# A change to a kernel

A Trainium2 kernel in raw Bass. Each change is traced through the code before it is run; then its result is given, and at the end why.

## The inputs

From the reference program:

~~~python
kernel_name = 'mk_xattn_ffn_d1_seqx_r4_d2e700'
~~~

The reference program's inputs, by name, type and shape:

~~~text
x: float32 [4, 512, 256]
ctx_1024: float32 [4, 64, 256]
L0_xattn_Wq: float32 [256, 256]
L0_xattn_bq: float32 [256]
L0_xattn_Wk: float32 [256, 256]
L0_xattn_bk: float32 [256]
L0_xattn_Wv: float32 [256, 256]
L0_xattn_bv: float32 [256]
L0_xattn_We: float32 [256, 256]
L0_xattn_be: float32 [256]
L0_ffn_router_w: float32 [256, 8]
L0_ffn_router_b: float32 [8]
L0_ffn_expert_up: float32 [8, 1024, 256]
L0_ffn_expert_down: float32 [8, 256, 1024]
~~~

## The kernel

This version passes the check below. Parts that the changes do not touch are left out, as marked.

~~~python
from contextlib import ExitStack
import concourse.bass as bass
from concourse import mybir
from concourse.alu_op_type import AluOpType as ALU
F32 = mybir.dt.float32
F32R = mybir.dt.float32r
BF16 = mybir.dt.bfloat16
I32 = mybir.dt.int32
U32 = mybir.dt.uint32
ACT = mybir.ActivationFunctionType
AX_X = mybir.AxisListType.X
P = 128
B, L, D = 4, 512, 256
S, H, HE = 64, 16, 16
NE, FF, TOPK = 8, 1024, 2
T = B * L
# ... lines 17 to 19 left out
KF = FF // P
MINT = 2
NT = T * TOPK // P + MINT * (NE - TOPK)
NU = NT // 2
# ... lines 24 to 75 left out
def build(nc, x, ctx_t, ctx_t2, wq, wk, wv, we, bqk, bv, be, router_w, router_b, up, down, const, out, rows):
    with ExitStack() as ctx:
        def sb(name, shape, dt=F32):
            return ctx.enter_context(nc.sbuf_tensor(name, shape, dt))
# ... lines 80 to 84 left out
        def c(name):
            a, b = CONST[name]
            return cst[:, a:b]
        sel_r = sb("sel_r", [P, 8, P], F32R)
        feat_r = sb("feat_r", [P, KD, P], F32R)
        zero_r = sb("zero_r", [P, P], F32R)
        upper_bf = sb("upper_bf", [P, P], BF16)
        ones_bf = sb("ones_bf", [P, P], BF16)
# ... lines 93 to 145 left out
        seen_bf = sb("seen_bf", [P, NE], BF16)
# ... lines 147 to 154 left out
        ntile, tend, tbeg, units, uend, ubeg, odd, alone, mix = (
            sb(n, [P, NE]) for n in ("ntile", "tend", "tbeg", "units", "uend", "ubeg", "odd", "alone", "mix"))
        big = sb("big", [P, NE, COLS - 1])
# ... lines 158 to 167 stand in the diff
        w_i, pool_i, split_i, te_i, tbase_i = (tab[i:i + 1, :] for i in range(5))
        nu_i = tab[5:6, 0:1]
        raw01 = sb("raw01", [P, 2, 1024])
        up_w = sb("up_w", [P, 2, 2, KD, FF], F32R)
        dn_w = sb("dn_w", [P, 2, KF, 2, D], F32R)
# ... lines 173 to 179 stand in the diff
                   (ctxT2[:, :, :, :].rearrange("p k b s -> p (k b s)")[:, 0:2 * XROW],
                    v_all[:, :, :].rearrange("p b n -> p (b n)")[:, 0:2 * XROW])]
        h_early = prob[:, :, :].rearrange("p i l -> p (i l)")
        he_h, he_l = (part[:, 0:2 * KF * P] for part in (hh, hl))
        raw = xall[:, :, :].rearrange("p t d -> p (t d)")
        y = [part.rearrange("p (t d) -> p t d", d=D) for part in
# ... lines 186 to 188 left out
        hT_h, hT_l = (part[:, :].rearrange("p (m l) -> p m l", m=KF) for part in (hh, hl))
# ... lines 190 to 192 left out
        bankA = ps("bankA", [P, 2, 512])
        bankC = ps("bankC", [P, 4, 512])
        bankD = ps("bankD", [P, 2, 512])
        bankB0, bankB1, bankM = bankC[:, 3, :], bankD[:, 0, :], bankD[:, 1, :]
# ... lines 197 to 202 left out
        v_se, v_less, v_xe, v_he, p_tot, p_xe, p_ue, p_de, a_xe, a_ge, a_ye = (
            sem(n) for n in "v_se v_less v_xe v_he p_tot p_xe p_ue p_de a_xe a_ge a_ye".split())
        v_table = sem("v_table")
        d_gather0, d_gather = sem("d_gather0"), sem("d_gather")
        d_add = sem("d_add")
        a_const, a_wsplit, a_k, a_v, a_xT, a_q, a_nmT, a_exp = (
            sem(n) for n in "a_const a_wsplit a_k a_v a_xT a_q a_nmT a_exp".split())
        a_av, a_den, a_rdT, a_at, a_x2T, a_ex, a_lgT, a_w01 = (
            sem(n) for n in "a_av a_den a_rdT a_at a_x2T a_ex a_lgT a_w01".split())
        a_fxT, a_gelu, a_whi = (
            sem(n) for n in "a_fxT a_gelu a_whi".split())
# ... lines 214 to 219 left out
        v_seen, v_comb, v_mbf, v_mtot, v_pos, v_key, v_hot, v_put = (
            sem(n) for n in "v_seen v_comb v_mbf v_mtot v_pos v_key v_hot v_put".split())
        v_pack, v_tab, v_slot, v_done, v_fxT, v_gate, v_fhT, v_y = (
            sem(n) for n in "v_pack v_tab v_slot v_done v_fxT v_gate v_fhT v_y".split())
# ... lines 224 to 229 left out
        p_kv, p_xT, p_q, p_s, p_nmT, p_sT, p_av, p_denT = (
            sem(n) for n in "p_kv p_xT p_q p_s p_nmT p_sT p_av p_denT".split())
        p_rdT, p_bc, p_proj, p_x2T, p_lg, p_pos, p_map, p_lgT = (
            sem(n) for n in "p_rdT p_bc p_proj p_x2T p_lg p_pos p_map p_lgT".split())
        p_fin, p_tab, p_fxT, p_up, p_dn0, p_dn = (
            sem(n) for n in "p_fin p_tab p_fxT p_up p_dn0 p_dn".split())
        block = ctx.enter_context(nc.Block())
        @block.sync
        def _(sp):
# ... lines 239 to 256 left out
            sp.dma_start(bv_b[:, :], bv.rearrange("(a n) -> a n", a=1).broadcast_to([P, D])).then_inc(d_w, 16)
            sp.dma_start(be_b[:, :], be.rearrange("(a n) -> a n", a=1).broadcast_to([64, D])).then_inc(d_w, 16)
            sp.dma_start(rb[:, :], router_b.rearrange("(a n) -> a n", a=1).broadcast_to([P, NE])).then_inc(d_w, 16)
            sp.wait_ge(g_zero, 2)
            zeros = zero_r[:, :].bitcast(F32)
            zeros_d = zeros.rearrange("p (a n) -> p a n", a=1).broadcast_to([P, KD, P])
            sp.dma_start(rows[T:T + P, 0:D].rearrange("p (a n) -> p a n", a=KD), zeros_d).then_inc(d_zero, 16)
            sp.dma_start(rows[T:T + P, D:XROW], zeros[:, 0:NE]).then_inc(d_zero, 16)
            sp.dma_start(rows[T - L:T, :].rearrange("(p t) (a n) -> p (t a) n", p=P, n=88),
                         zeros[:, 0:88].rearrange("p (a n) -> p a n", a=1).broadcast_to([P, 3 * LT, 88])).then_inc(d_zero, 16)
            sp.dma_start(out[T:T + P, :].rearrange("p (a n) -> p a n", a=KD), zeros_d).then_inc(d_zero, 16)
            def load01(i):
                if not (isinstance(i, int) and i == 0):
                    sp.wait_ge(v_w01, 2 * i)
                sp.dma_start(raw01[:, 0, :], up[bass.ds(i, 1)].rearrange("a p n -> (a p) n")).then_inc(d_raw01, 16)
                sp.dma_start(raw01[:, 1, :], down[bass.ds(i, 1)].rearrange("a p n -> (a p) n")).then_inc(d_raw01, 16)
            def store(g):
                sp.wait_ge(v_x1, 2 * g + 2)
                sp.dma_start(out[bass.ds(g * L, L), :].rearrange("(t p) d -> p t d", p=P),
                             xall[:, bass.ds(g * LT, LT), :]).then_inc(d_x1, 16)
# ... lines 277 to 296 left out
        def _(pool):
            g = nc.gpsimd
            g.memset(rw[:, :, :], 0.0).then_inc(g_rw, 1)
            g.memset(prime[:, 3:4], 0.0).then_inc(g_zero, 1)
            g.memset(zero_r[:, :].bitcast(F32), 0.0).then_inc(g_zero, 1)
# ... lines 302 to 310 left out
            def key_blocks(b):
# ... lines 312 to 315 left out
                for part, src in ((kbd_h, kT_h), (kbd_l, kT_l)):
                    for k in range(KD):
                        cols = src[:, k, bass.ds(b * S, S)].rearrange("p (a s) -> p a s", a=1)
                        g.tensor_tensor(part[:, k, :, :], cols.broadcast_to([P, 8, S]),
                                        c("head").rearrange("p (h a) -> p h a", a=1).broadcast_to([P, 8, S]),
                                        ALU.mult).then_inc(g_kbd, 1)
            def value_blocks(b):
# ... lines 323 to 328 left out
                g.tensor_tensor(vbd[:, :, :].rearrange("p j (h e) -> p j h e", h=2),
                                v_b[:, :].rearrange("p (j h e) -> p j h e", h=2, e=HE),
                                c("densel")[:, 0:2].rearrange("p (a h b) -> p a h b", a=1, b=1)
                                .broadcast_to([P, 8, 2, HE]), ALU.mult).then_inc(g_vbd, 1)
# ... lines 333 to 341 left out
            def settle(n=2):
                g.tensor_tensor(prime[0:1, n:n + 1], prime[0:1, 3:4], prime[0:1, 3:4], ALU.add)
# ... lines 344 to 371 left out
            def give(ring, t):
                n = 3 * ring + t
                g.indirect_dma_start(out, bass.IndirectOffsetOnAxis(idx_s[:, n:n + 1], 0), y[ring][:, t, :], None,
                                     bounds_check=T + P - 1, compute_op=ALU.add).then_inc(d_add, 16)
            def pool_word(u):
                return pool.value_load(pool_i[:, bass.ds(u, 1)], min_val=0, max_val=256 * (MAPC - 2) - 1)
            def gather(u, ring):
                word = pool_word(u)
                g.tensor_copy(idx_g[:, 3 * ring:3 * ring + 3], slot[:, bass.ds(word // 256, 3)]).then_inc(g_gi, 1)
                pool.wait_ge(g_gi, u + 1)
                pool.wait_ge(v_gate, u)
                settle()
                fetch(ring, 0).then_inc(d_gather, 16)
                fetch(ring, 1).then_inc(d_gather, 16)
                with pool.If(word // 2 % 2 > 0):
                    fetch(ring, 2).then_inc(d_gather, 16)
            def add(u, ring):
                word = pool_word(u)
                base = word // 4 % 64
                g.tensor_copy(idx_s[:, 3 * ring:3 * ring + 3], slot[:, bass.ds(word // 256, 3)]).then_inc(g_si, 1)
                with pool.If(nu > u + 1):
                    gather(u + 2, ring)
                pool.wait_ge(g_si, u + 1)
# ... lines 395 to 407 stand in the diff
                fetch(0, t).then_inc(d_gather0, 16)
            add_early(0, 1)
            pool.wait_ge(v_tab, 1)
            nu = pool.value_load(nu_i, min_val=NE, max_val=NU)
# ... lines 412 to 414 left out
            with pool.Fori(0, NU // 2) as i:
                u = 2 * i
                with pool.If(nu > u):
                    add(u, 0)
                    with pool.If(nu > u + 1):
                        add(u + 1, 1)
        @block.scalar
        def _(act):
            a = nc.scalar
            def attention_constants():
                act.wait_ge(d_const, 16)
                a.activation(upper_bf[:, :], c("upper"), ACT.Identity).then_inc(a_const, 1)
                a.activation(ones_bf[:, :], c("ones"), ACT.Identity).then_inc(a_const, 1)
# ... lines 428 to 445 left out
            def x_high(b, n):
                bank = bankA[:, 1, :] if isinstance(b, int) and b == 0 and n else bankB1
                act.wait_ge(p_xT, 2 * b + n + 1)
                a.activation(xnT_h[:, :, n * 256:(n + 1) * 256].rearrange("p k (t l) -> p t k l", t=2),
                     bank[:, :].rearrange("p (t k l) -> p t k l", t=2, k=KD), ACT.Identity).then_inc(a_xT, 1)
# ... lines 451 to 455 left out
            def max_turn(b):
                act.wait_ge(p_nmT, b + 1)
                a.activation(nmxT[:, :], bankC[:, 2, :], ACT.Identity).then_inc(a_nmT, 1)
            def exps(b, js):
                for j in js:
# ... lines 461 to 465 left out
                    a.activation(prob[:, j % 4, :], bankC[:, j % 3, :], ACT.Exp, scale=SCALE).then_inc(a_exp, 1)
# ... lines 467 to 472 left out
            def rden_turn(b):
                act.wait_ge(p_rdT, b + 1)
                a.activation(rdT[:, :], bankA[:, 1, :], ACT.Identity).then_inc(a_rdT, 1)
# ... lines 476 to 490 left out
            def high01(i):
                act.wait_ge(d_raw01, 32 * (i + 1))
                a.activation(up_flat[:, 0, bass.ds(i, 1), :], raw01[:, 0:1, :], ACT.Identity).then_inc(a_w01, 1)
# ... lines 494 to 512 left out
            values(1)
            max_turn(0)
            act.wait_ge(v_wsplit, 2)
# ... lines 516 to 524 stand in the diff
                q_high(i)
                rden_turn(i - 1)
                att_high(i - 1)
# ... lines 528 to 533 left out
                if i + 1 < B:
                    x_high(i + 1, 0)
# ... lines 536 to 543 left out
            def x_high_early(e, bank):
                act.wait_ge(p_xe, e + 1)
                a.activation(xnT_h[:, e, :], bank, ACT.Identity).then_inc(a_xe, 1)
            def gelu_early(e, b):
# ... lines 548 to 550 left out
                a.activation(h_early[:, o], bankC[:, b % 2, :], ACT.Gelu).then_inc(a_ge, 1)
            def result_early(e):
                act.wait_ge(p_de, e + 1)
                for t in range(2):
                    a.activation(xn[:, 2 * e + t, :], bankC[:, 2, t * D:(t + 1) * D], ACT.Identity,
                                 scale=x_early[e][:, t, D + e:D + e + 1]).then_inc(a_ye, 1)
# ... lines 557 to 566 left out
            for b in range(4):
                gelu_early(1, b)
            def x_high_f(u):
# ... lines 570 to 578 stand in the diff
                    bank = bankC[:, 2 * (q % 2):2 * (q % 2) + 2, 0:n * P]
                    a.activation(hT_h[:, 2 * q:2 * q + 2, 0:n * P], bank, ACT.Gelu)
                    a.activation(hbuf[q][:, :, 0:n * P], bank, ACT.Gelu).then_inc(a_gelu, 1)
            def weights_high(other, nraw, half):
                act.wait_ge(d_rawd if half else d_rawu, 64 * nraw)
                for n in range(2):
                    if half:
                        a.activation(dn_w[:, bass.ds(other, 1), 4 * n:4 * n + 4, 0, :].rearrange("p a c n -> p (a c) n"),
                             raw[:, 2048 + n * 1024:2048 + (n + 1) * 1024].rearrange("p (c n) -> p c n", c=4), ACT.Identity)\
                                 .then_inc(a_whi, 1)
                    else:
                        a.activation(up_w[:, 0, bass.ds(other, 1), n, :], raw[:, n * FF:(n + 1) * FF], ACT.Identity)\
                            .then_inc(a_whi, 1)
            act.wait_ge(v_tab, 1)
            nu = act.value_load(nu_i, min_val=NE, max_val=NU)
            def unit(u):
                word = act.value_load(split_i[:, bass.ds(u, 1)], min_val=0, max_val=255)
# ... lines 596 to 611 left out
        def _(dve):
            v = nc.vector
            v.memset(seen[:, :], 0.0).then_inc(v_seen, 1)
            v.memset(seen_bf[:, :], 0.0).then_inc(v_seen, 1)
# ... lines 616 to 618 left out
            v.memset(less_r[:, :].bitcast(F32), 0.0).then_inc(v_less, 1)
            v.memset(more_r[:, :].bitcast(F32), 0.0).then_inc(v_less, 1)
            v.memset(one_r[32:33, :].bitcast(F32), 1.0).then_inc(v_one, 1)
            v.memset(be_r[64:P, :].bitcast(F32), 0.0).then_inc(v_one, 1)
            def settle(n):
                v.memset(prime[:, n:n + 1], 0.0)
# ... lines 625 to 633 left out
            def norm1(b):
# ... lines 635 to 639 left out
                for k in range(LT):
                    tt = b * LT + k
                    v.tensor_scalar(xn[:, k, :], xall[:, bass.ds(tt, 1), :].rearrange("p a d -> p (a d)"),
                                        mv1[:, bass.ds(tt, 1), 0], rstd1[:, bass.ds(tt, 1)],
                                        ALU.subtract, ALU.mult).then_inc(v_xn, 1)
            def x_low(b, n):
                bank = bankA[:, 1, :] if isinstance(b, int) and b == 0 and n else bankB1
# ... lines 647 to 672 left out
            def rden_split(b):
                dve.wait_ge(p_denT, b + 1)
                dv = bankA[:, 0, :].rearrange("p (t i r) -> p t i r", t=LT, i=4)[:, :, :, 0:4]
                v.reciprocal(rden[:, :, :, :], dv).then_inc(v_rden, 1)
                dve.wait_ge(v_rden, b + 1)
                hi = rdm[:, :, 0:H].rearrange("p t (i r) -> p t i r", i=4)
                lo = rdm[:, :, H:2 * H].rearrange("p t (i r) -> p t i r", i=4)
                v.tensor_copy(hi.bitcast(F32R), rden[:, :, :, :]).then_inc(v_rdh, 1)
                dve.wait_ge(v_rdh, b + 1)
                v.tensor_tensor(lo.bitcast(F32R), rden[:, :, :, :], hi, ALU.subtract).then_inc(v_rdl, 1)
            def att(b):
                for k in range(KD):
                    dve.wait_ge(a_av, KD * b + k + 1)
                    dve.wait_ge(p_bc, KD * b + k + 1)
                    v.tensor_tensor(av[:, k, :], bankA[:, k, :], av[:, k, :], ALU.mult).then_inc(v_att, 1)
# ... lines 688 to 692 left out
            def low01(i):
                dve.wait_ge(d_raw01, 32 * (i + 1))
                dve.wait_ge(a_w01, 2 * (i + 1))
                v.tensor_tensor(up_flat[:, 1, bass.ds(i, 1), :], raw01[:, 0:1, :],
                                up_flat[:, 0, bass.ds(i, 1), :].bitcast(F32), ALU.subtract).then_inc(v_w01, 1)
                v.tensor_tensor(dn_flat[:, bass.ds(4 * i, 4), 1, :],
                                raw01[:, 1, :].rearrange("p (c n) -> p c n", c=4),
                                dn_flat[:, bass.ds(4 * i, 4), 0, :].bitcast(F32), ALU.subtract).then_inc(v_w01, 1)
            up_flat = up_w[:, :, :, :, :].rearrange("p h b k n -> p h (b k) n")
            dn_flat = dn_w[:, :, :, :, :].rearrange("p b k h n -> p (b k) h n")
            def residual_norm2(b):
# ... lines 704 to 722 left out
                for k in range(LT):
                    dve.wait_ge(g_rstd2, 2 * b + k // 2 + 1)
                    v.tensor_scalar(xr[:, k, 0:D], xall[:, bass.ds(b * LT + k, 1), :].rearrange("p a d -> p (a d)"),
                                    mv2[:, k, 0:1], rstd2[:, k:k + 1], ALU.subtract, ALU.mult).then_inc(v_xn2, 1)
# ... lines 727 to 737 left out
            def router(b):
# ... lines 739 to 743 left out
                v.tensor_tensor(pr[:, :, :], ex[:, :, :], bc3(lrec[:, :], NE), ALU.mult).then_inc(v_pr, 1)
# ... lines 745 to 752 left out
            def chosen(b):
# ... lines 754 to 764 left out
                v.tensor_tensor(xr[:, :, D:XROW], pr[:, :, :], msum[:, :, :], ALU.mult).then_inc(v_comb, 1)
            def count(b):
                v.tensor_reduce(mtot[:, :], msum[:, :, :].rearrange("p t e -> p e t"), AX_X, ALU.add)\
                    .then_inc(v_mtot, 1)
                dve.wait_ge(v_mtot, b + 1)
                dve.wait_ge(p_pos, b + 1)
                v.tensor_tensor(seen[:, :], seen[:, :], mtot[:, :], ALU.add).then_inc(v_seen, 1)
                dve.wait_ge(v_seen, 2 * b + 3)
                v.tensor_copy(seen_bf[:, :], seen[:, :]).then_inc(v_seen, 1)
            def own_counts(b, counts):
                dve.wait_ge(p_pos, b + 1)
                v.tensor_tensor(pk[:, :, :, :], mk[:, :, :, :],
                                    counts[:, 0:LT * NE].rearrange("p (a t e) -> p a t e", a=1, t=LT)
                                    .broadcast_to([P, TOPK, LT, NE]), ALU.mult).then_inc(v_pos, 1)
            def ranks(b):
                dve.wait_ge(v_pos, 4 * b + 1)
                v.tensor_reduce(rank[:, :], pk[:, :, :, :].rearrange("p k t e -> p (k t) e"), AX_X, ALU.add)\
                    .then_inc(v_pos, 1)
                dve.wait_ge(v_pos, 4 * b + 2)
                v.tensor_tensor(cmp[:, :, :], bc3(rank[:, :], COLS - 1),
                                    c("step").rearrange("p (a n) -> p a n", a=1).broadcast_to([P, TOPK * LT, COLS - 1]),
                                    ALU.is_ge).then_inc(v_pos, 1)
                dve.wait_ge(v_pos, 4 * b + 3)
                v.tensor_reduce(ltile[:, :], cmp[:, :, :], AX_X, ALU.add).then_inc(v_pos, 1)
                dve.wait_ge(v_pos, 4 * b + 4)
                v.scalar_tensor_tensor(out=lrow[:, :], in0=ltile[:, :], scalar=-float(P), in1=rank[:, :],
                                           op0=ALU.mult, op1=ALU.add).then_inc(v_key, 1)
                v.scalar_tensor_tensor(out=key[:, :], in0=ef[:, :, :].rearrange("p k t -> p (k t)"),
                                           scalar=float(COLS), in1=ltile[:, :], op0=ALU.mult, op1=ALU.add)\
                                               .then_inc(v_key, 1)
                dve.wait_ge(v_key, 3 * b + 1)
                a0 = CONST["token"][0]
                tok = cst[:, bass.ds(a0 + b * LT, LT)].rearrange("p (a t) -> p a t", a=1).broadcast_to([P, TOPK, LT])
                v.tensor_tensor(val[:, :].rearrange("p (k t) -> p k t", k=TOPK), tok,
                                    lrow[:, :].rearrange("p (k t) -> p k t", k=TOPK), ALU.subtract).then_inc(v_key, 1)
            def puts(b, half):
                dve.wait_ge(v_key, 3 * b + 3)
                for q in range(4 * half, 4 * half + 4):
                    dve.wait_ge(p_map, 8 * b + max(q - 3, 0) + 1)
                    v.tensor_scalar(hot[:, q % 4, :], c("iota"), lrow[:, q:q + 1], None, ALU.is_equal)\
                        .then_inc(v_hot, 1)
                    v.tensor_scalar(put[:, q % 4, :], c("iota"), key[:, q:q + 1], val[:, q:q + 1],
                                        ALU.is_equal, ALU.mult).then_inc(v_put, 1)
# ... lines 808 to 826 left out
            dve.wait_ge(v_seen, 2)
# ... lines 828 to 837 left out
            v.tensor_tensor(be_r[32:64, :], be_b[32:64, :], be_r[32:64, :].bitcast(F32), ALU.subtract)\
                .then_inc(v_be, 1)
            norm1(1)
# ... lines 841 to 846 stand in the diff
                    router(i - 2)
                x_low(i, 1)
                if i >= 2:
                    chosen(i - 2)
                q_low(i, (0,))
                rden_split(i - 1)
                q_low(i, (1,))
                if i >= 2:
                    own_counts(i - 2, bankC[:, 2, :])
                maxima(i, 0)
                maxima(i, 1)
                att(i - 1)
                maxima(i, 2)
# ... lines 860 to 883 stand in the diff
                v.tensor_tensor(xnT_l[:, e, :], bank, xnT_h[:, e, :].bitcast(F32), ALU.subtract).then_inc(v_xe, 1)
            def h_low_early(e, b):
# ... lines 886 to 889 left out
            v.tensor_scalar(se[:, :].rearrange("p (e c) -> p e c", e=2),
                            bankM[:, 0:2 * COLS].rearrange("p (e c) -> p e c", e=2)[:, :, 0:2], c("spare"), None,
# ... lines 892 to 902 stand in the diff
            residual_norm2(B - 1)
            for b in range(4):
# ... lines 905 to 909 left out
            own_counts(B - 1, bankB1)
            ranks(B - 1)
            v.tensor_tensor(big[:, :, :], bc3(bankB1[:, LT * NE:(LT + 1) * NE], COLS - 1),
                                c("step").rearrange("p (a n) -> p a n", a=1).broadcast_to([P, NE, COLS - 1]),
# ... lines 914 to 932 left out
            v.tensor_tensor_scan(uend[:, :], c("ones")[:, 0:NE], units[:, :], 0.0, ALU.mult, ALU.add).then_inc(v_table, 1)
            v.tensor_tensor_scan(tend[:, :], c("ones")[:, 0:NE], ntile[:, :], 0.0, ALU.mult, ALU.add).then_inc(v_table, 1)
            v.scalar_tensor_tensor(out=odd[:, :], in0=units[:, :], scalar=-2.0, in1=ntile[:, :],
                                   op0=ALU.mult, op1=ALU.add).then_inc(v_table, 1)
            dve.wait_ge(v_table, 8)
            v.tensor_tensor(ubeg[:, :], uend[:, :], units[:, :], ALU.subtract).then_inc(v_table, 1)
            v.tensor_tensor(tbeg[:, :], tend[:, :], ntile[:, :], ALU.subtract).then_inc(v_table, 1)
            v.tensor_copy(pack[:, 5:8], uend[:, NE - 1:NE].broadcast_to([P, 3])).then_inc(v_table, 1)
            v.scalar_tensor_tensor(out=mix[:, :], in0=odd[:, :], scalar=2.0, in1=alone[:, :],
                                   op0=ALU.mult, op1=ALU.add).then_inc(v_table, 1)
            h_low_early(1, 2)
            dve.wait_ge(v_table, 12)
            v.tensor_scalar(on[:, :], ubeg[:, :], c("tile"), None, ALU.is_le).then_inc(v_table, 1)
            for part, at, op, factor in ((onb, "tile", ALU.is_le, ubeg[:, :]), (ont, "tile", ALU.is_le, tbeg[:, :]),
# ... lines 947 to 949 left out
                v.scalar_tensor_tensor(out=part[:, :], in0=ubeg[:, :], scalar=c(at), in1=factor,
                                       op0=op, op1=ALU.mult).then_inc(v_table, 1)
# ... lines 952 to 958 left out
            v.tensor_scalar(tone[:, :], tb[:, :], -1.0, c("tile"), ALU.mult, ALU.add).then_inc(v_table, 1)
            v.tensor_scalar(tlt[:, :], te1[:, :], float(NE) - 0.5, None, ALU.is_lt).then_inc(v_table, 1)
            v.tensor_scalar(pack[:, 3:4], te1[:, :], -1.0, None, ALU.add).then_inc(v_table, 1)
            v.tensor_scalar(tafter[:, :], te1[:, :], 2.5, 2.0 * 256, ALU.is_lt, ALU.mult).then_inc(v_table, 1)
            v.tensor_tensor(tcol[:, :], todd[:, :], tt[:, :], ALU.subtract).then_inc(v_table, 1)
            v.tensor_scalar(pack[:, 4:5], tprev[:, :], c("base"), 0.0, ALU.add, ALU.max).then_inc(v_table, 1)
            for part, low, high, factor in ((tword, tpar, tthree, 2.0), (taword, tthree, tpar, 2.0),
                                            (tpool, tmix, todd, 4.0), (tnext, todd, tthree, 1.5)):
                v.scalar_tensor_tensor(out=part[:, :], in0=high[:, :], scalar=factor, in1=low[:, :],
# ... lines 968 to 991 stand in the diff
                e = 0 if isinstance(u, int) and u == 0 else dve.value_load(te_i[:, bass.ds(u, 1)], min_val=0, max_val=NE - 1)
                if not (isinstance(u, int) and u == 0):
                    dve.wait_ge(v_y, 2 * u)
                dve.wait_ge(p_fxT, u + 1)
                settle(19)
                v.tensor_copy(gate[:, 3 * ring:3 * ring + 3].rearrange("p (t a) -> p t a", a=1),
                              xr[:, 0:3, bass.ds(D + e, 1)]).then_inc(v_gate, 1)
# ... lines 999 to 1003 left out
            def h_low(u, n):
                for q in range(4):
                    dve.wait_ge(a_gelu, 4 * u + q + 3)
# ... lines 1007 to 1013 stand in the diff
                for n in range(2):
                    dve.wait_ge(a_whi, 4 * e + 2 * half + n + 1)
                    settle(10 + 2 * half + n)
                    if half:
                        dst = dn_w[:, bass.ds(other, 1), 4 * n:4 * n + 4, :, :].rearrange("p a c h n -> p (a c) h n")
# ... lines 1019 to 1022 left out
                    else:
                        v.tensor_tensor(up_w[:, 1, bass.ds(other, 1), n, :].rearrange("p a n -> p (a n)"),
# ... lines 1025 to 1028 left out
            v.memset(prime[:, 1:2], 0.0).then_inc(v_wlo, 8)
            v.memset(prime[:, 15:16], 0.0).then_inc(v_y, 2)
            dve.wait_ge(v_tab, 1)
            nu = dve.value_load(nu_i, min_val=NE, max_val=NU)
            def unit(u, ring):
                word = dve.value_load(split_i[:, bass.ds(u, 1)], min_val=0, max_val=255)
                done = dve.value_load(tbase_i[:, bass.ds(u, 1)], min_val=0, max_val=NT)
                sp_e, other, three = word // 32, 1 - word // 2 % 2, word % 2
                with dve.If(three > 0):
# ... lines 1038 to 1040 left out
                x_low_f(u + 1, 1 - ring)
                with dve.If(sp_e > 1):
                    weights_low(sp_e, other, 0)
# ... lines 1044 to 1055 stand in the diff
                with dve.If(nu > u):
                    unit(u, 0)
                    with dve.If(nu > u + 1):
                        unit(u + 1, 1)
            total = dve.value_load(tbase_i[:, bass.ds(nu + 1, 1)], min_val=0, max_val=NT)
            dve.wait_ge(d_add, 16 * total + 64)
            settle(16)
        @block.tensor
        def _(pe):
            mm = nc.tensor.matmul
            ident = c("ident")
            def three(out_, left_h, left_l, right_h, right_l, first, last):
# ... lines 1068 to 1084 left out
            def x_turn(b, n):
                bank = bankA[:, 1, :] if isinstance(b, int) and b == 0 and n else bankB1
                if not (isinstance(b, int) and b == 0):
                    pe.wait_ge(v_xT, 2 * b + n)
                for t in range(2):
                    pe.wait_ge(v_xn, LT * b + 2 * n + t + 1)
                    for k in range(KD):
                        o = (t * KD + k) * P
                        last = nc.tensor.transpose(bank[:, o:o + P], xn[:, 2 * n + t, k * P:(k + 1) * P], ident)
                last.then_inc(p_xT, 1)
# ... lines 1095 to 1127 left out
            def scores_turned(b, js):
                for j in js:
# ... lines 1130 to 1138 left out
                    mm(bankC[:, j % 3, :], sel_r[:, j, :], nmxT[:, :], start=False, stop=True).then_inc(p_sT, 1)
            def weighted(b, j):
# ... lines 1141 to 1146 left out
                mm(bankA[o, j // 4, :], vbd[:, j, :], prob[:, j % 4, :], start=True, stop=True).then_inc(p_av, 1)
            def denominator(b, j):
# ... lines 1149 to 1152 left out
                mm(bankB0[o, :], c("densel")[:, 32 * k:32 * k + 32], prob[:, j % 4, :], start=(k == 0),
                   stop=(k == 1), skip_group_check=True).then_inc(p_av, 1)
# ... lines 1155 to 1160 left out
            def rden_turn(b):
                pe.wait_ge(v_rdl, b + 1)
                pe.wait_ge(a_av, KD * b + 2)
                for t in range(LT):
                    last = nc.tensor.transpose(bankA[:, 1, t * P:(t + 1) * P], rdm[:, t, :], ident)
                last.then_inc(p_rdT, 1)
            def spread(b):
                pe.wait_ge(a_rdT, b + 1)
                pe.wait_ge(a_av, KD * b + 2)
                for k in range(KD):
                    mm(bankA[:, k, :], feat_r[:, k, :], rdT[:, :], start=True, stop=True).then_inc(p_bc, 1)
            def project_out(b):
                pe.wait_ge(v_be, 1)
                pe.wait_ge(v_one, 4)
                bias_2 = be_r[:, :].rearrange("p (a n) -> p a n", a=1).broadcast_to([P, 2, D])
                for n in range(2):
                    mm(bankB[n][:, :], one_r[:, :], bias_2, start=True, stop=False, skip_group_check=True)
                for n in range(2):
                    for k in range(KD):
                        pe.wait_ge(a_at, KD * b + k + 1)
                        for h in range(2):
                            o = slice((2 * n + h) * P, (2 * n + h + 1) * P)
                            out_ = bankB[n][:, h * D:(h + 1) * D]
                            mm(out_, at_h[:, k, o], we_h[:, k, :], start=False, stop=False, skip_group_check=True)
                            mm(out_, at_h[:, k, o], we_l[:, k, :], start=False, stop=False, skip_group_check=True)
                    for k in range(KD):
                        pe.wait_ge(v_at, KD * b + k + 1)
                        for h in range(2):
                            o = slice((2 * n + h) * P, (2 * n + h + 1) * P)
                            last = mm(bankB[n][:, h * D:(h + 1) * D], at_l[:, k, o], we_h[:, k, :], start=False,
                                      stop=(k == KD - 1), skip_group_check=True)
                    last.then_inc(p_proj, 1)
# ... lines 1193 to 1211 left out
            def positions(b, counts):
                pe.wait_ge(v_mbf, b + 1)
                pe.wait_ge(v_seen, 2 * b + 2)
                last_batch = isinstance(b, int) and b == B - 1
                flat = msum_bf[:, :, :].rearrange("p t e -> p (t e)")
                if last_batch:
# ... lines 1218 to 1221 left out
                    pe.wait_ge(v_less, 4)
                    mm(everyone, one_r[0:32, :], less_r[:, :], start=False, stop=True, skip_group_check=True)
                mm(counts[:, 0:LT * NE], upper_bf[:, :], flat, start=True, stop=False, skip_group_check=True)
                for d in range(1, LT):
                    mm(counts[:, d * NE:LT * NE], ones_bf[:, :], flat[:, 0:(LT - d) * NE], start=False,
                       stop=False, skip_group_check=True)
                if last_batch:
                    mm(counts[:, 0:LT * NE], one_r[0:32, :],
                       more_r[:, :].rearrange("p (a e) -> p a e", a=1).broadcast_to([32, LT, NE]), start=False,
                       stop=False, skip_group_check=True)
                mm(counts[:, 0:LT * NE], ones_bf[:, :],
                   seen_bf[:, :].rearrange("p (a e) -> p a e", a=1).broadcast_to([P, LT, NE]), start=False,
                   stop=True, skip_group_check=True).then_inc(p_pos, 1)
            def slots(b, half):
                for q in range(4 * half, 4 * half + 4):
                    pe.wait_ge(v_hot, 8 * b + q + 1)
# ... lines 1238 to 1251 stand in the diff
            keys()
            pe.wait_ge(g_zero, 4)
            mm(bankM[:, 0:P], zero_r[:, :], zero_r[:, :], start=True, stop=False, skip_group_check=True)\
# ... lines 1255 to 1258 left out
                scores(0, t)
            values_of_two(1)
            max_turn(0)
# ... lines 1262 to 1274 stand in the diff
                    denominator(i - 1, j)
                project_q(i, (1,))
                den_turn(i - 1)
                project_q(i, (0,))
                if i >= 2:
                    positions(i - 2, bankC[:, 2, :])
                scores(i, 0)
                rden_turn(i - 1)
# ... lines 1283 to 1286 left out
                project_out(i - 1)
# ... lines 1288 to 1290 left out
                for j in range(4):
                    weighted(i, j)
                logits(i - 1)
# ... lines 1294 to 1301 stand in the diff
                batch(i)
# ... lines 1303 to 1314 stand in the diff
                    for t in range(2):
                        o = (2 * k + t) * P
                        last = nc.tensor.transpose(bank[:, o:o + P], x_early[e][:, t, k * P:(k + 1) * P], ident)
                last.then_inc(p_xe, 1)
            def up_early(e, b):
# ... lines 1320 to 1323 left out
                for m in (2 * b, 2 * b + 1):
                    w = slice(m * P, (m + 1) * P)
                    for k in range(KD):
                        o = slice(k * 2 * P, (k + 1) * 2 * P)
                        last = three(bankC[:, b % 2, (m % 2) * 2 * P:(m % 2 + 1) * 2 * P], up_w[:, 0, e, k, w],
                                     up_w[:, 1, e, k, w], xnT_h[:, e, o], xnT_l[:, e, o], k == 0, k == KD - 1)
                last.then_inc(p_ue, 1)
            def table_turn():
                pe.wait_ge(v_pack, 1)
                mm(bankM[0:8, 0:NTAB], pack[0:NTAB, :], ident[0:NTAB, 0:NTAB], start=True, stop=False)
                mm(bankM[0:8, 0:NTAB], pack2[0:NTAB, :], ident[0:NTAB, 1:NTAB + 1], start=False, stop=True)\
                    .then_inc(p_tab, 1)
            def down_early(e, t):
                if e and t == 0:
                    pe.wait_ge(a_ye, 2 * e)
                out_ = bankC[:, 2, t * D:(t + 1) * D]
# ... lines 1340 to 1346 stand in the diff
                    mm(out_, he_h[:, h], dn_w[:, e, m, 1, :], start=False, stop=False)
                    last = mm(out_, he_l[:, h], dn_w[:, e, m, 0, :], start=False, stop=(m == KF - 1))
                if t == 1:
                    last.then_inc(p_de, 1)
# ... lines 1351 to 1365 stand in the diff
            up_early(0, 2)
            x2_turn(B - 1)
            up_early(0, 3)
# ... lines 1369 to 1373 left out
            positions(B - 1, bankB1)
# ... lines 1375 to 1377 left out
            slots(B - 1, 0)
            up_early(1, 1)
            slots(B - 1, 1)
            mm(bankM[:, 0:P], zero_r[:, :], zero_r[:, :], start=False, stop=True, skip_group_check=True)\
                .then_inc(p_fin, 1)
            up_early(1, 2)
            def x_turn_f(t):
                for k in range(KD):
                    last = nc.tensor.transpose(bankA[:, k, t * P:(t + 1) * P], xr[:, t, k * P:(k + 1) * P], ident)
# ... lines 1387 to 1392 stand in the diff
            x_turn_f(1).then_inc(p_fxT, 1)
            down_early(1, 1)
# ... lines 1395 to 1400 stand in the diff
                            last = three(bankC[:, 2 * (q % 2) + m % 2, 0:n * P], up_w[:, 0, par, k, w],
# ... lines 1402 to 1448 stand in the diff
    from concourse.bass_utils import run_bass_kernel_spmd
    a = {k: np.asarray(v_) for k, v_ in inputs.items()}
    ctx_ = a["ctx_1024"]
    up = a["L0_ffn_expert_up"].transpose(0, 2, 1).reshape(2 * NE, P, FF)
    down = a["L0_ffn_expert_down"].transpose(0, 2, 1).reshape(NE, 2, 4, P, D).transpose(0, 1, 3, 2, 4)
    arrays = {
        "x": a["x"].reshape(T, D),
        "ctx_t": ctx_.transpose(2, 0, 1).reshape(D, B * S),
        "ctx_t2": np.concatenate([ctx_, ctx_], axis=1).transpose(2, 0, 1).reshape(D, B * 2 * S),
# ... lines 1458 to 1474 left out
~~~

## The check

Each version is built for the chip and then run in the instruction-level simulator with its race detector on. The run must end, and the outputs must be finite and agree with the reference within bounds. A version can fail by a data race, a semaphore race, a deadlock, NaN or inf, wrong values, a read of memory that it has not written, or a refusal by the build. The simulator fills memory that was never written with NaN and refuses most reads of bytes that still belong to an earlier tile.

## Change 1, to the kernel above

~~~diff
--- before.py
+++ after.py
@@ -158,10 +158,10 @@
         on, onb, ont, onf, onp, onq, ono, onm = (
             sb(n, [P, NE]) for n in ("on", "onb", "ont", "onf", "onp", "onq", "ono", "onm"))
         (te1, tb, tt, tpar, tprev, tthree, todd, tmix, tone, tlt, tafter, tcol, tword, taword, tsec, tsp, traw, tsum,
-         tpool, tplace, tnext) = (
+         tpool, tplace, tnext, tnone) = (
             sb(n, [P, 1]) for n in ("te1", "tb", "tt", "tpar", "tprev", "tthree", "todd", "tmix", "tone", "tlt",
                                     "tafter", "tcol", "tword", "taword", "tsec", "tsp", "traw", "tsum", "tpool",
-                                    "tplace", "tnext"))
+                                    "tplace", "tnext", "tnone"))
         pack2 = sb("pack2", [P, 8])
         pack = sb("pack", [P, 8])
         tab = sb("tab", [8, NTAB], I32)
@@ -173,7 +173,7 @@
         idx_g = sb("idx_g", [P, 6], I32)
         idx_s = sb("idx_s", [P, 6], I32)
         gate = sb("gate", [P, 6])
-        prime = sb("prime", [P, 20])
+        prime = sb("prime", [P, 24])
         se = sb("se", [P, 4], I32)
         less_r, more_r = sb("less_r", [32, NE], F32R), sb("more_r", [32, NE], F32R)
         x_early = [part.rearrange("p (t n) -> p t n", t=2) for part in
@@ -395,13 +395,13 @@
                 pool.wait_ge(d_add, 16 * base + 64)
                 pool.wait_ge(v_y, 2 * u + 3)
                 settle(17)
-                with pool.If(word // 2 % 2 > 0):
-                    give(ring, 2)
                 give(ring, 0)
                 pool.wait_ge(v_y, 2 * u + 4)
                 pool.wait_ge(d_add, 16 * (base + word % 2) + 64)
                 settle(18)
                 give(ring, 1)
+                with pool.If(word // 2 % 2 > 0):
+                    give(ring, 2)
             g.tensor_copy(idx_g[:, 0:3], slot[:, 2:5]).then_inc(g_gi, 1)
             pool.wait_ge(g_gi, 1)
             for t in range(3):
@@ -516,9 +516,10 @@
             act.wait_ge(p_kv, 4)
             exps(0, range(4))
             av_copy(0, 0)
-            x_high(1, 0)
             def batch(i):
                 exps(i - 1, range(4, 8))
+                if i == 1:
+                    x_high(1, 0)
                 x_high(i, 1)
                 den_copy(i - 1)
                 av_copy(i - 1, 1)
@@ -570,9 +571,10 @@
                 act.wait_ge(p_fxT, u + 1)
                 a.activation(xT_h, bankA[:, :, 0:TRI], ACT.Identity).then_inc(a_fxT, 1)
             x_high_f(0)
+            a.activation(prime[:, 0:1], c("ones")[:, 0:1], ACT.Gelu).then_inc(a_whi, 8)
+            a.activation(prime[:, 14:15], c("ones")[:, 0:1], ACT.Gelu).then_inc(a_gelu, 1)
             result_early(1)
-            a.activation(prime[:, 0:1], c("ones")[:, 0:1], ACT.Gelu).then_inc(a_whi, 8)
-            a.activation(prime[:, 14:15], c("ones")[:, 0:1], ACT.Gelu).then_inc(a_gelu, 2)
+            a.activation(prime[:, 20:21], c("ones")[:, 0:1], ACT.Gelu).then_inc(a_gelu, 1)
             def gelu(u, n):
                 for q in range(4):
                     act.wait_ge(p_up, 4 * u + q + 1)
@@ -841,6 +843,7 @@
             def batch(i):
                 x_low(i, 0)
                 if i >= 3:
+                    puts(i - 3, 0)
                     puts(i - 3, 1)
                 low01(i - 1)
                 if i >= 2:
@@ -860,24 +863,25 @@
                 att_low(i - 1)
                 maxima(i, 3)
                 max_split(i)
-                if i >= 2:
-                    ranks(i - 2)
-                    count(i - 2)
                 residual_norm2(i - 1)
                 if i + 1 < B:
                     norm1(i + 1)
                 if i >= 2:
-                    puts(i - 2, 0)
+                    ranks(i - 2)
+                    count(i - 2)
                 logits(i - 1)
             for i in range(1, B):
                 batch(i)
             router(B - 2)
             chosen(B - 2)
+            puts(B - 3, 0)
             puts(B - 3, 1)
             own_counts(B - 2, bankB1)
             ranks(B - 2)
             count(B - 2)
+            rden_split(B - 1)
             puts(B - 2, 0)
+            att(B - 1)
             puts(B - 2, 1)
             def x_low_early(e, bank):
                 dve.wait_ge(a_xe, e + 1)
@@ -892,11 +896,9 @@
                             ALU.add).then_inc(v_se, 1)
             dve.wait_ge(p_tot, 1)
             dve.wait_ge(v_less, 2)
-            v.tensor_scalar(less_r[:, 0:2], bankB1[0:32, 64:66], 2.0 * P, -1.0, ALU.min, ALU.mult).then_inc(v_less, 1)
+            v.tensor_scalar(less_r[:, 0:2], bankC[0:32, 1, 0:2], 2.0 * P, -1.0, ALU.min, ALU.mult).then_inc(v_less, 1)
             dve.wait_ge(v_less, 3)
             v.tensor_scalar(more_r[:, 0:2], less_r[:, 0:2].bitcast(F32), 2.0 * P, None, ALU.add).then_inc(v_less, 1)
-            rden_split(B - 1)
-            att(B - 1)
             att_low(B - 1)
             x_low_early(0, bankC[:, 2, :])
             low01(B - 1)
@@ -968,24 +970,26 @@
                                        op0=ALU.mult, op1=ALU.add).then_inc(v_table, 1)
             dve.wait_ge(v_table, 38)
             v.tensor_scalar(tsec[:, :], tone[:, :], 0.0, tlt[:, :], ALU.is_equal, ALU.mult).then_inc(v_table, 1)
-            v.scalar_tensor_tensor(out=pack[:, 0:1], in0=pack[:, 3:4], scalar=4.0, in1=tword[:, :],
+            v.scalar_tensor_tensor(out=tword[:, :], in0=pack[:, 3:4], scalar=4.0, in1=tword[:, :],
                                    op0=ALU.mult, op1=ALU.add).then_inc(v_table, 1)
+            v.tensor_scalar(tnone[:, :], uend[:, NE - 1:NE], c("tile"), 4096.0, ALU.is_le, ALU.mult).then_inc(v_table, 1)
             v.scalar_tensor_tensor(out=tcol[:, :], in0=pack[:, 3:4], scalar=float(COLS), in1=tcol[:, :],
                                    op0=ALU.mult, op1=ALU.add).then_inc(v_table, 1)
             v.tensor_scalar(tplace[:, :], tpool[:, :], c("place"), tafter[:, :], ALU.add, ALU.add).then_inc(v_table, 1)
             v.tensor_scalar(tnext[:, :], tnext[:, :], 64.0, c("turn"), ALU.mult, ALU.add).then_inc(v_table, 1)
-            dve.wait_ge(v_table, 43)
+            dve.wait_ge(v_table, 44)
+            v.tensor_tensor(pack[:, 0:1], tword[:, :], tnone[:, :], ALU.add).then_inc(v_table, 1)
             v.tensor_tensor(tsp[:, :], te1[:, :], tsec[:, :], ALU.mult).then_inc(v_table, 1)
             v.scalar_tensor_tensor(out=pack[:, 1:2], in0=tcol[:, :], scalar=256.0, in1=tplace[:, :],
                                    op0=ALU.mult, op1=ALU.add).then_inc(v_table, 1)
             dve.wait_ge(g_pack, 1)
             v.scalar_tensor_tensor(out=pack2[:, 0:1], in0=odd[:, 0:1], scalar=-64.0, in1=tnext[:, :],
                                    op0=ALU.mult, op1=ALU.add).then_inc(v_table, 1)
-            dve.wait_ge(v_table, 46)
+            dve.wait_ge(v_table, 48)
             v.tensor_scalar(traw[:, :], tsp[:, :], -1.0, 1.0, ALU.add, ALU.max).then_inc(v_table, 1)
             v.scalar_tensor_tensor(out=tsum[:, :], in0=tsp[:, :], scalar=32.0, in1=taword[:, :],
                                    op0=ALU.mult, op1=ALU.add).then_inc(v_table, 1)
-            dve.wait_ge(v_table, 48)
+            dve.wait_ge(v_table, 50)
             v.scalar_tensor_tensor(out=pack[:, 2:3], in0=traw[:, :], scalar=4.0, in1=tsum[:, :],
                                    op0=ALU.mult, op1=ALU.add).then_inc(v_pack, 1)
             def x_low_f(u, ring):
@@ -1007,7 +1011,7 @@
                     v.tensor_tensor(hT_l[:, 2 * q:2 * q + 2, 0:n * P], hbuf[q][:, :, 0:n * P],
                                     hT_h[:, 2 * q:2 * q + 2, 0:n * P].bitcast(F32), ALU.subtract).then_inc(v_fhT, 1)
             def result(ring, t):
-                bank = bankC[:, 0, :] if t == 2 else bankD[:, t, :]
+                bank = bankC[:, 2, :] if t == 2 else bankD[:, t, :]
                 return v.tensor_scalar(y[ring][:, t, :], bank[:, 0:D],
                                        gate[:, 3 * ring + t:3 * ring + t + 1], None, ALU.mult)
             def weights_low(e, other, half):
@@ -1044,12 +1048,13 @@
                 dve.wait_ge(p_dn0, u + 1)
                 dve.wait_ge(d_add, 16 * done + 64)
                 settle(16)
-                with dve.If(three > 0):
-                    result(ring, 2)
                 result(ring, 0).then_inc(v_y, 1)
                 with dve.If(sp_e > 1):
                     weights_low(sp_e, other, 1)
                 dve.wait_ge(p_dn, u + 1)
+                settle(21)
+                with dve.If(three > 0):
+                    result(ring, 2)
                 result(ring, 1).then_inc(v_y, 1)
             with dve.Fori(0, NU // 2) as i:
                 u = 2 * i
@@ -1238,14 +1243,12 @@
                     pe.wait_ge(v_put, 8 * b + q + 1)
                     mm(bankM[:, 0:P], hot[:, q % 4, :], put[:, q % 4, :], start=False, stop=False,
                        skip_group_check=True).then_inc(p_map, 1)
-            def keep_busy(bank, n):
-                zeros = zero_r[:, :].rearrange("p (a n) -> p a n", a=1).broadcast_to([P, 4, P])
+            def keep_busy(bank, n, wide=2):
+                zeros = zero_r[:, :].rearrange("p (a n) -> p a n", a=1).broadcast_to([P, wide, P])
                 for _ in range(n):
-                    mm(bankC[:, bank, :], zero_r[:, :], zeros, start=True, stop=True)
+                    mm(bankC[:, bank, 0:wide * P], zero_r[:, :], zeros, start=True, stop=True)
             pe.wait_ge(g_zero, 2)
-            for _ in range(47):
-                mm(bankC[:, 2, 0:32], zero_r[:, :], zero_r[:, 0:32], start=True, stop=True)
-            keep_busy(2, 15)
+            keep_busy(2, 15, 4)
             pe.wait_ge(d_const, 16)
             x_turn(0, 0)
             x_turn(0, 1)
@@ -1262,13 +1265,15 @@
             scores_turned(0, range(4))
             for j in range(4):
                 weighted(0, j)
-            x_turn(1, 0)
             for j in range(4):
                 denominator(0, j)
             def batch(i):
                 scores_turned(i - 1, range(4, 8))
+                if i == 1:
+                    x_turn(1, 0)
                 x_turn(i, 1)
                 if i >= 3:
+                    slots(i - 3, 0)
                     slots(i - 3, 1)
                 for j in range(4, 8):
                     weighted(i - 1, j)
@@ -1294,8 +1299,6 @@
                 if i + 1 < B:
                     x_turn(i + 1, 0)
                 logits_turn(i - 1)
-                if i >= 2:
-                    slots(i - 2, 0)
                 for j in range(4):
                     denominator(i, j)
             for i in range(1, B):
@@ -1303,12 +1306,8 @@
             scores_turned(B - 1, range(4, 6))
             positions(B - 2, bankB1)
             scores_turned(B - 1, range(6, 8))
+            slots(B - 3, 0)
             slots(B - 3, 1)
-            slots(B - 2, 0)
-            slots(B - 2, 1)
-            pe.wait_ge(v_seen, 2 * B)
-            mm(bankB1[:, 64:64 + NE], ones_bf[:, :], seen_bf[:, :], start=True, stop=True, skip_group_check=True)\
-                .then_inc(p_tot, 1)
             def x_turn_early(e, bank):
                 pe.wait_ge(d_early[e], 32)
                 for k in range(KD):
@@ -1340,7 +1339,7 @@
                 for m in range(KF):
                     if t == 0 and m % 2 == 0:
                         pe.wait_ge(v_he, 4 * e + m // 2 + 1)
-                    if e and t and m == KF // 2:
+                    if e and t and m == 2:
                         table_turn()
                     h = slice((2 * m + t) * P, (2 * m + t + 1) * P)
                     mm(out_, he_h[:, h], dn_w[:, e, m, 0, :], start=(m == 0), stop=False)
@@ -1351,15 +1350,21 @@
             for j in range(4, 8):
                 weighted(B - 1, j)
                 denominator(B - 1, j)
-            keep_busy(0, 3)
+            keep_busy(0, 6)
             den_turn(B - 1)
+            keep_busy(0, 8)
+            rden_turn(B - 1)
             keep_busy(0, 4)
-            rden_turn(B - 1)
-            keep_busy(0, 2)
+            slots(B - 2, 0)
             spread(B - 1)
+            keep_busy(0, 6)
+            slots(B - 2, 1)
+            pe.wait_ge(v_seen, 2 * B)
+            mm(bankC[:, 1, 0:NE], ones_bf[:, :], seen_bf[:, :], start=True, stop=True, skip_group_check=True)\
+                .then_inc(p_tot, 1)
+            project_out(B - 1)
             x_turn_early(0, bankC[:, 2, :])
             keep_busy(0, 6)
-            project_out(B - 1)
             pe.wait_ge(v_w01, 4)
             up_early(0, 0)
             up_early(0, 1)
@@ -1387,6 +1392,7 @@
                 return last
             up_early(1, 3)
             down_early(1, 0)
+            keep_busy(3, 11)
             pe.wait_ge(d_gather0, 48)
             x_turn_f(2)
             x_turn_f(0)
@@ -1395,6 +1401,8 @@
             def up_product(u, par, n):
                 for q in range(4):
                     pe.wait_ge(a_gelu, 4 * u + q + 1)
+                    if q == 1:
+                        pe.wait_ge(v_y, 2 * u + 2)
                     for m in (2 * q, 2 * q + 1):
                         w = slice(m * P, (m + 1) * P)
                         for k in range(KD):
@@ -1402,47 +1410,47 @@
                                          up_w[:, 1, par, k, w], xT_h[:, k, 0:n * P], xT_l[:, k, 0:n * P],
                                          k == 0, k == KD - 1)
                     last.then_inc(p_up, 1)
-            def down_tile(u, par, t, first):
-                out_ = bankC[:, 0, 0:D] if t == 2 else bankD[:, t, 0:D]
+            def down_tile(u, w, t, first):
+                out_ = bankC[:, 2, 0:D] if t == 2 else bankD[:, t, 0:D]
                 for m in range(KF):
                     if first and m % 2 == 0:
                         pe.wait_ge(v_fhT, 4 * u + m // 2 + 1)
                     o = slice(t * P, (t + 1) * P)
-                    w_h, w_l = (dn_w[:, bass.ds(par, 1), m, part, :].rearrange("p a n -> p (a n)") for part in range(2))
+                    w_h, w_l = w[2 * m], w[2 * m + 1]
                     mm(out_, hT_h[:, m, o], w_h, start=(m == 0), stop=False)
                     mm(out_, hT_h[:, m, o], w_l, start=False, stop=False)
                     last = mm(out_, hT_l[:, m, o], w_h, start=False, stop=(m == KF - 1))
                 return last
             pe.wait_ge(v_tab, 1)
-            nu = pe.value_load(nu_i, min_val=NE, max_val=NU)
             def table_word(u):
-                return pe.value_load(w_i[:, bass.ds(u, 1)], min_val=0, max_val=64 * NT + 63)
+                return pe.value_load(w_i[:, bass.ds(u, 1)], min_val=0, max_val=8191)
             next_word = pe.alloc_register("next_word")
             pe.reg_mov(next_word, table_word(0))
             with pe.Fori(0, NU) as u:
-                with pe.If(nu > u):
-                    word = pe.snap(next_word, min_val=0, max_val=64 * NT + 63)
+                word = pe.snap(next_word, min_val=0, max_val=8191)
+                with pe.If(word < 4096):
                     e, three_, par = word // 4 % 8, word // 2 % 2, word % 2
                     pe.wait_ge(v_wlo, 4 * e + 2)
                     pe.wait_ge(v_fxT, u + 1)
-                    pe.wait_ge(v_y, 2 * u + 1)
                     for n in (2, 3):
                         for p in range(2):
                             with pe.If(word % 4 == 2 * (n - 2) + p):
                                 up_product(u, p, n)
-                    pe.wait_ge(d_gather, 16 * (word // 64))
+                    pe.wait_ge(d_gather, 16 * (word // 64 % 64))
                     with pe.If(word // 32 % 2 > 0):
                         x_turn_f(2)
                     x_turn_f(0)
                     x_turn_f(1).then_inc(p_fxT, 1)
                     pe.wait_ge(v_wlo, 4 * e + 4)
                     pe.wait_ge(v_y, 2 * u + 2)
+                    weights = [dn_w[:, bass.ds(par, 1), m, part, :].rearrange("p a n -> p (a n)")
+                               for m in range(KF) for part in range(2)]
+                    down_tile(u, weights, 0, True).then_inc(p_dn0, 1)
                     with pe.If(three_ > 0):
-                        pe.wait_ge(a_gelu, 4 * u + 5)
-                        down_tile(u, par, 2, True)
-                    down_tile(u, par, 0, True).then_inc(p_dn0, 1)
+                        pe.wait_ge(a_gelu, 4 * u + 6)
+                        down_tile(u, weights, 2, False)
                     pe.reg_mov(next_word, table_word(u + 1))
-                    down_tile(u, par, 1, False).then_inc(p_dn, 1)
+                    down_tile(u, weights, 1, False).then_inc(p_dn, 1)
 def kernel(**inputs):
     import numpy as np
     import concourse.bacc as bacc
~~~

### Trace

1. Hunks in order.
 - New `tnone` [P,1]; `prime` grows from 20 to 24 columns.
 - Pool `add`: `give(ring, 2)` moves from first to last.
 - ACT: `x_high(1, 0)` moves into `batch(1)` after the exps. The `a_whi` primer comes before `result_early(1)`; the `a_gelu` primer of 2 becomes 1 before and 1 after it.
 - DVE: `puts(b, 0)` joins `puts(b, 1)` one batch later; `ranks`/`count` follow `norm1`; `rden_split(3)` and `att(3)` go among `puts(2, *)`; `less_r` reads bankC bank 1.
 - Table: `tnone` and an extra add, with waits 44, 48, 50.
 - `result(…, 2)` reads bankC bank 2, after `p_dn`.
 - PE: `keep_busy` gets a width; `x_turn(1,0)` and the slots move; `project_out(3)` precedes `x_turn_early(0)`; `table_turn` at m=2; `keep_busy(3, 11)` is new; tile 2 goes to bank 2 after tile 0; the loop tests `word < 4096`.

2. v_table counts. After 38: tsec 39, tword 40, tnone 41, tcol 42, tplace 43, tnext 44; the wait is 44. Then pack0 45, tsp 46, pack1 47, pack2 48; the wait is 48. traw and tsum give 49 and 50; the wait is 50, then `v_pack`. pack0 is therefore complete before `table_turn`. `tword` in place is elementwise, its earlier write covered by 38.

3. Does the 4096 flag stop the PE at the right trip? NT = 32 + 12 = 44, so NU = 22; the old word is at most 64*44+63 = 2879. `uend[NE-1] <= tile` is 0 for u < nu and 1 at u = nu, so w(nu) lies between 4096 and 6975, inside 8191. `table_word(u + 1)` runs only inside the If, so index nu is the last loaded, as it was before. From then on `next_word` stays at or above 4096 and the remaining trips skip. `word // 64 % 64` drops the flag; 44 fits in 64. pack2, the shifted part, carries no flag, so w(nu-1) stays clean.

4. Banks in the unit loop. a_gelu after unit u's product q is 4u+q+3. `up_product(u)` q=0 writes banks 0,1 and waits 4u+1, the previous unit's q=2 read of banks 0,1. Tile 2 no longer uses bank 0, so the removed `v_y 2u+1` protected nothing that remains there. q=1 writes banks 2,3 and waits 4u+2 (previous q=3) plus `v_y, 2 * u + 2`. With 2 primed, result(u-1,1) brings v_y to 2u+2, and `result(ring, 2)` stands before it on the in-order DVE. `down_tile(u, …, 2)` writes bank 2 after a_gelu 4u+6, which is q=3 of this unit. Its `first` is False, but tile 0 has waited all four v_fhT. No bank overlap.

5. Unit 0: q=0 may start after the first a_gelu primer while `result_early(1)` still reads bankC 2. That product writes banks 0,1 only. q=1 needs a_gelu 2, whose activation follows `result_early(1)` in ACT's FIFO. `prime[:, 20:21]` and DVE's `settle(21)` use distinct columns inside 24.

6. Could q=1's v_y wait hang? For unit u+1 it needs 2u+4. DVE unit u needs p_fxT u+2, p_dn0 and p_dn of unit u, all issued before PE enters u+1, and d_add from older gives. No cycle.

7. Gives: `give(ring, 2)` follows v_y 2u+4, which covers y[:,2]. Old p_dn0 covered tile 2; now `dve.wait_ge(p_dn, u + 1)` does. With `word % 2` set, the wait base+1 has only give 0 outstanding. The next add waits on its own base count; the formula for base is partly left out, but the number of gives is unchanged.

8. `x_turn(1,0)` sits after scores_turned(0,4..7). Those need exps, and the denominators of 0..3 are already issued. ACT does exps 4..7, then x_high(1,0); DVE's x_low(1,0) gives v_xT 3, which `x_turn(1,1)` wants. Order agrees on all three engines.

9. puts/slots in batch i=3: DVE does x_low(3,0), puts(0,0), puts(0,1), and later ranks(1), so key, lrow and val survive. Puts q=4 waits p_map 2, served by slots(0,0), which PE issues after x_turn(3,1), itself needing only v_xT 7 and norm1(3). After the loop, puts(1,*) come before ranks(2), and PE has slots(1,*) after positions(2), whose v_seen 6 comes from count(1) in batch 3. Moving count after residual_norm2 delays v_seen, but positions consume it only in the next batch.

10. Tail. DVE: count(2), rden_split(3), puts(2,0), att(3), puts(2,1). PE: den_turn, rden_turn, slots(2,0), spread, slots(2,1). rden_split needs den_turn; rden_turn needs v_rdl; puts(2,0) needs p_map 17; att needs spread; puts(2,1) needs p_map 18 from slots(2,0). No crossing. v_seen 2B = 8 is 2 + 3*2, reached by count(2).

11. Total into bankC 1: exp j=7 read bank 1 (7 % 3), and `weighted(B-1, 7)` consumes that exp earlier on PE. DVE reads it before att_low(3) and x_low_early(0). The next writer, up_early(0,1), follows project_out(3), which waits v_at from att_low(3). Closed. project_out's bias writes to bankB1 follow v_seen 8, hence after own_counts(2).

12. project_out(3) before x_turn_early(0): it needs a_at from ACT. If ACT ran x_high_early(0) before att_high(3), this would hang. Those ACT lines are left out. DVE's printed order is att_low(3), then x_low_early(0), with no conflict.

13. `keep_busy(3, 11)` writes bank 3 after slots(3,*). The last bankB0 results (`logits_turn` of batch 3) feed logits and v_hot, on which PE has waited. `keep_busy(2, 15, 4)` writes 512 columns, one bank. Table turn at m=2 needs v_pack, which waits on nothing from down_early(1,1).

14. Weighing: every printed count and bank closes. The riskiest new access is tile 2 in bank 2, closed by `pe.wait_ge(a_gelu, 4 * u + 6)` and the v_y wait at q == 1. The unseen ACT order in step 12 is the residual doubt. The forecast is a pass.

Verdict before the run: it passes the check (chance of passing: 84 in 100).

### Result

The version passed the check.

## Why change 1 passed

A near version failed with a data race:

~~~text
PsumBankConflict: PSUM bank conflict (core 0): Activation READ(bankA) and the earlier PE WRITE(bankA) both use PSUM bank 0, partitions 64-95, and nothing orders them: the earlier instruction is PE instruction #97 and engine Activation is only synchronized with PE instructions through #96.
Prior Instruction I-2602 :  PE Matmult wait:S[a_exp]>=3 out=[dt.float32@bankA_set+65536:[[1024, 32], [1, 512]]] in=[dt.float32@prob_set+1024:[[2048, 128], [1, 512]], dt.float32@vbd_set+64:[[256, 128], [1, 32]]] start_tensor_calc=True stop_tensor_calc=True tile_size=(128, 32) tile_position=(0, 64)  update:S[p_av]++1
[cut]
~~~

From that version to this one:

~~~diff
--- before.py
+++ after.py
@@ -897,5 +897,5 @@
             dve.wait_ge(p_tot, 1)
             dve.wait_ge(v_less, 2)
-            v.tensor_scalar(less_r[:, 0:2], bankC[0:32, 3, 0:2], 2.0 * P, -1.0, ALU.min, ALU.mult).then_inc(v_less, 1)
+            v.tensor_scalar(less_r[:, 0:2], bankC[0:32, 1, 0:2], 2.0 * P, -1.0, ALU.min, ALU.mult).then_inc(v_less, 1)
             dve.wait_ge(v_less, 3)
             v.tensor_scalar(more_r[:, 0:2], less_r[:, 0:2].bitcast(F32), 2.0 * P, None, ALU.add).then_inc(v_less, 1)
@@ -1266,4 +1266,5 @@
             for j in range(4):
                 weighted(0, j)
+            for j in range(4):
                 denominator(0, j)
             def batch(i):
@@ -1360,5 +1361,5 @@
             slots(B - 2, 1)
             pe.wait_ge(v_seen, 2 * B)
-            mm(bankC[:, 3, 0:NE], ones_bf[:, :], seen_bf[:, :], start=True, stop=True, skip_group_check=True)\
+            mm(bankC[:, 1, 0:NE], ones_bf[:, :], seen_bf[:, :], start=True, stop=True, skip_group_check=True)\
                 .then_inc(p_tot, 1)
             project_out(B - 1)
~~~

Each `weighted` ends in `.then_inc(p_av, 1)`, and so does each `denominator`. A reader of bankA bank 0 that counts `p_av` therefore relies on PE issue order. This version keeps all four `weighted(0, j)` in one loop and all four `denominator(0, j)` in the next; only `x_turn(1, 0)` left the gap between them.

The near version ran both in one loop. Its first four increments then came from weighted 0, denominator 0, weighted 1 and denominator 1. The message fits: the earlier write waits `S[a_exp]>=3`, covers partitions 64-95 (j=2) and is PE #97, while Activation is synchronized only through #96. The reader is likely `av_copy(0, 0)`, with a wait for four; its body is left out. With separate loops, four increments cover partitions 0-127. The deciding rule is the code's counting plus the message. The Trainium skill adds that two engines on one bank and quadrant collide.

The near version also put the total in bankC bank 3, which is `bankB0`. `project_out(B - 1)` follows at once, and its bias matmul likely targets that bank with no printed wait on the DVE read; that hazard was not run. In bank 1 the next writer, `up_early(0, 1)`, follows `project_out`, whose `v_at` waits need `att_low(B - 1)`, issued after the read.

On a chip. No chip run of this version is shown, and a pass in the simulator leaves that open.

The trace in hindsight. The forecast was right. Steps 4, 5 and 11 carried it, and their counts hold: product q of unit u leaves a_gelu at 4u+q+3, and the q=1 wait on v_y of 2u+2 meets the primed 2 plus two per unit. The trace never tested the order of the `p_av` increments beside the removed `x_turn(1, 0)`, the point that the near version broke; step 8 checked only the moved turn, partly on left-out waits in `scores_turned`. Step 11 did close the bank 1 total. Steps 7 and 12 rested on left-out lines (the base formula, the ACT order); the pass settles in the simulator that neither races nor hangs there.

To carry over. When calls are moved or loops merged on PE and several of them increment one semaphore, list which instructions make up the first N increments and check that every write that the waiting reader needs is still among them or issued on PE before the last of them.
